# A change to a kernel

A Trainium2 kernel in raw Bass. Each change is traced through the code before it is run; then its result is given, and at the end why.

## The inputs

From the reference program:

~~~python
kernel_name = 'mk_seq_postln_d1_jaxref_r8_d91f28'
~~~

The reference program's inputs, by name, type and shape:

~~~text
L0_attn_x: float32 [8, 512, 256]
L0_attn_w_qkv: float32 [256, 768]
L0_attn_w_out: float32 [256, 256]
L0_ffn_gate_w: float32 [16, 256]
L0_ffn_gate_b: float32 [16]
L0_ffn_w1: float32 [16, 176, 256]
L0_ffn_b1: float32 [16, 176]
L0_ffn_w2: float32 [16, 256, 176]
L0_ffn_b2: float32 [16, 256]
L0_ffn_w3: float32 [16, 176, 256]
L0_ffn_b3: float32 [16, 176]
L0_ffn_ws1: float32 [352, 256]
L0_ffn_bs1: float32 [352]
L0_ffn_ws2: float32 [256, 352]
L0_ffn_bs2: float32 [256]
L0_ffn_ws3: float32 [352, 256]
L0_ffn_bs3: float32 [352]
~~~

## The kernel

This version passes the check below. Parts that the changes do not touch are left out, as marked.

~~~python
from contextlib import ExitStack
import numpy as np
import concourse.bass as bass
from concourse import mybir
P = 128
B, S, D = 8, 512, 256
HEADS, HD = 16, 16
E, H, HS, TOP_K = 16, 176, 352, 6
KD = D // P
QT = S // P
GH = 4
NG = HEADS // GH
SUBS = 8
STACK = 6 * HD
SHIFT_ROWS = 3
Q_BLOCKS = (0, 0, 0, 1, 1, 2)
K_BLOCKS = (0, 1, 2, 0, 1, 0)
# ... lines 18 to 46 left out
ST_BANKS, SM_BANKS = 2, 3
assert SF % ST_BANKS == 0
SCORE_FILLS = (
    [(3, (h,)) for h in range(4)] + [(2, (h,)) for h in range(4)] + [(1, (0, 1)), (1, (2, 3)), (0, (0, 1, 2, 3))]
)
FILLS_OF_SUB = [
    [2, 1, 2, 2, 0, 2, 0, 2],
    [2, 1, 2, 1, 1, 2, 0, 2],
    [2, 1, 2, 1, 1, 2, 0, 2],
# ... lines 56 to 62 stand in the diff
}
REST_AT = {(0, 2): 0, (0, 3): 1, (0, 6): 2, (0, 7): 3}
PARTS_AT = {(0, 3): 0, (0, 4): 1, (0, 7): 2, (1, 0): 3}
SUM_AT = {(1, 4): 0, (1, 6): 1}
STATS_AT = {(1, 5): 0, (1, 6): 1}
INVERSE_AT = (1, 7)
NORMALIZE_AT = {(2, 1): 0, (2, 2): 1}
ROUTE_AT = {(3, 1): 0, (3, 2): 1, (3, 4): 2, (3, 5): 3, (3, 6): 4}
SOFTMAX_AT = (3, 2)
# ... lines 72 to 81 left out
MAXIMA_AHEAD = [
    [1, 2, 2, 1, 2, 2, 0, 0],
    [1, 1, 2, 0, 2, 2, 0, 0],
    [1, 2, 2, 1, 1, 2, 0, 2],
    [1, 2, 2, 1, 1, 2, 0, 0],
]
PROBS_AHEAD = [
    [2, 2, 2, 2, 1, 2, 1, 2],
    [2, 2, 2, 2, 1, 2, 1, 2],
# ... lines 91 to 100 stand in the diff
SCATTERS_AT.update({(1, s): 1 for s in (2, 3, 4, 5)})
SCATTERS_AT.update({(2, s): 1 for s in (0, 1, 2, 3, 6, 7)})
SCATTERS_AT.update({(3, s): 2 if s in (2, 4, 6) else 1 for s in range(SUBS)})
RANK_AT = (0, 0)
ROWS_TILE = 1
FIRST_W_AT = {(0, 4): 0, (1, 0): 1, (1, 4): 2, (2, 0): 3, (2, 4): 4, (3, 0): 5}
EPILOGUE_AT = {2: "t0", 3: "t1", 5: "p0", 6: "p1", 9: "x0", 10: "x1", 12: "r", 15: "d"}
INVERSE_TILE, NORMALIZE_TILE, SOFTMAX_TILE, STORE_X1_TILE, RANK_TILE = 7, 8, 13, 11, 16
TABLE_TILES, FIRST_W_BEHIND_TABLES = (17, 18, 20), 17
# ... lines 110 to 124 left out
def key_of(stage, g=None):
    return [k for k in MISC if MISC[k] == stage and g in (None, k[0])][0]
def has(b, g, stage):
    first, last = isinstance(b, int) and b == 0, isinstance(b, int) and b == B - 1
    if first and stage in BATCH_BEFORE:
        return False
    return not (last and (stage in NEXT_BATCH or (stage == "m" and g == NG - 1)))
MISC_FIRST = [k for k in MISC if has(0, k[0], MISC[k])]
def fill_of(n, b=1):
    return n % 2, (b - 1) * (len(MISC) // 2) + (n + 1) // 2
def fill_no(b, key):
    if isinstance(b, int) and b == 0:
        return fill_of(len(PROLOGUE) + MISC_FIRST.index(key) + 1)
    keys = list(MISC)
    if isinstance(b, int) and b == B - 1:
        keys = [k for k in keys if has(b, k[0], MISC[k])]
    return fill_of(len(PROLOGUE) + len(MISC_FIRST) + keys.index(key) + 1, b)
FILLS_BEFORE_EPILOGUE = (
    len(PROLOGUE) + len(MISC_FIRST) + (B - 2) * len(MISC) + len([k for k in MISC if has(B - 1, k[0], MISC[k])])
)
assert len(MISC) % 2 == 0
def epilogue_fill(stage):
    return fill_of(FILLS_BEFORE_EPILOGUE + EPILOGUE.index(stage) + 1)
def postln_layer(nc, xT, x, wqk, wv, wo, gw, gb, ws, we, b13, b2s, out):
# ... lines 149 to 154 left out
    def sem(name):
        return ctx.enter_context(nc.semaphore(name))
    def sb(name, shape, dt=fp32, where=ctx):
        return where.enter_context(nc.sbuf_tensor(name, shape, dt))
    def sa(name, shape, dt=fp32):
        return sb(name, shape, dt, phase_a)
    with ctx:
# ... lines 162 to 182 left out
        stack_q, stack_k = [None, None], [None, None]
        stack_q[0] = sa("stack_q0", [P, HEADS, S], bf16)
        stack_k[0] = sa("stack_k0", [P, HEADS, S], bf16)
        parts = [[sa(f"{n}_{p}", [P, 2, S], bf16) for p in ("h", "m", "l")] for n in ("q", "k")]
        rest = sa("rest", [P, 2, S])
# ... lines 188 to 191 left out
        stack_q[1] = sa("stack_q1", [P, HEADS, S], bf16)
        stack_k[1] = sa("stack_k1", [P, HEADS, S], bf16)
        probs = [sa(f"probs{kt}", [P, GH, S - P * kt]) for kt in range(QT)]
        values = [sa(f"values{n}", [P, QT, HEADS, 32]) for n in range(2)]
# ... lines 196 to 222 left out
        before = sa("before", [P, P], bf16)
# ... lines 224 to 271 left out
        x1T_late = [sb(f"x1T_late{n}", [P, 2, KD, HT_TOK], f32r) for n in range(HALVES - HC1 - 2)]
        fin_stats = sb("fin_stats", [P, HALVES, HALF, 6])
        fin_mv = sb("fin_mv", [P, HALVES, HALF, 2])
        fin_var = sb("fin_var", [P, HALVES, HALF])
        fin_rstd = sb("fin_rstd", [P, HALVES, HALF])
        fin_shift = sb("fin_shift", [P, HALVES, HALF])
        psum = ctx.enter_context(nc.psum_tensor("psum", [P, 8, S], fp32))
        st = [psum[:, n, :] for n in range(ST_BANKS)]
        sm = [psum[:, n, :] for n in (2, 4, 5)]
# ... lines 281 to 287 stand in the diff
        ht_ps = [psum[:, n, :] for n in (3, 7)]
        tables_ps = psum[:, 3, :]
        wqk_loaded = sem("wqk_loaded")
        w_loaded = sem("w_loaded")
        gw_loaded = sem("gw_loaded")
        xT_loaded = sem("xT_loaded")
        xres_loaded = sem("xres_loaded")
        cleared = sem("cleared")
        ones_set = sem("ones_set")
        consts = sem("consts")
        w_hi_done = sem("w_hi_done")
        w_lo_done = sem("w_lo_done")
        xT_hi_done = sem("xT_hi_done")
        xT_lo_done = sem("xT_lo_done")
        misc_full = [sem(f"misc_full{n}") for n in range(2)]
        misc_free = [sem(f"misc_free{n}") for n in range(2)]
# ... lines 304 to 310 stand in the diff
        shift_loaded = sem("shift_loaded")
        st_full = sem("st_full")
        exp_done = sem("exp_done")
        mask_done = sem("mask_done")
        pv_done = sem("pv_done")
        attn_T_done = sem("attn_T_done")
        rows_full = sem("rows_full")
        rows_used = sem("rows_used")
        recip_done = sem("recip_done")
# ... lines 320 to 397 left out
            body(0, True, False)
            with eng.Fori(0, BLOCKS // UNROLL - 2) as turn:
                body(UNROLL * turn + UNROLL, False, False)
            body(BLOCKS - UNROLL, False, True)
        @block.sync
        def _(sp):
            sp.dma_start(wqk_raw, wqk).then_inc(wqk_loaded, 16)
            sp.dma_start(xT_raw[:], xT[0]).then_inc(xT_loaded, 16)
            sp.dma_start(wv_raw, wv).then_inc(w_loaded, 16)
# ... lines 407 to 421 stand in the diff
                    sp.dma_start(
                        stack_q[par][STACK + j:STACK + j + 1, GH * g:GH * g + GH, :], shift_parts[gpar][j][:]
                    ).then_inc(shift_loaded, 16)
            def iteration(b, par):
                last = isinstance(b, int) and b == LAST
                first = isinstance(b, int) and b == 0
                if not last:
                    sp.wait_ge(xT_lo_done, b + 2)
                    sp.dma_start(xT_raw[:], xT[b + 2]).then_inc(xT_loaded, 16)
# ... lines 431 to 433 left out
                if not last:
                    if not first:
                        sp.wait_ge(st_full, SF * NG * b)
                    load_stack(b + 1, 1 - par, 0)
                load_shift(4 * b + 1, par, 1, 1)
                if last:
                    load_w(3)
                if not last:
                    load_stack(b + 1, 1 - par, 1)
                load_shift(4 * b + 2, par, 0, 2)
# ... lines 444 to 449 left out
                load_shift(4 * b + 3, par, 1, 3)
# ... lines 451 to 453 left out
                if not first:
                    store_x1(b - 1, 1 - par)
                if not last:
                    load_shift(4 * b + 4, 1 - par, 0, 0)
# ... lines 458 to 463 left out
                if i >= 2:
                    sp.wait_ge(wt_lo, i - 1)
                if i < ST:
                    sp.dma_start(w_raw[i % 2][:, 0:6 * P], ws[i]).then_inc(wt_loaded[i % 2], 16)
                else:
                    sp.dma_start(w_raw[i % 2][:], we[W_ORDER[i - ST]]).then_inc(wt_loaded[i % 2], 16)
            def load_x1T(hc, buf, loaded):
                sp.wait_ge(x1_stored, STORED * (hc // 2 + 2))
# ... lines 472 to 478 stand in the diff
                load_w(1)
                load_x1T(0, X1T[0], x1T_loaded[0])
                load_x1T(1, X1T[1], x1T_loaded[1])
            def store_pads():
                sp.wait_ge(pad_rows_done, 1)
                for e in range(0, E, 4):
                    rows = nc.values_load_multi_w_load_instructions(
                        pad_rows[0:1, e:e + 4], engines=[mybir.EngineType.SP], min_val=0, max_val=UNUSED_ROW,
# ... lines 487 to 514 left out
            def load_final(i):
                rows = slice(i * HT_TOK, i * HT_TOK + HT_TOK)
                for dst, src in ((fin_x, x1_d), (fin_z, z_d)):
                    sp.dma_start(dst[i][:], src[rows].rearrange("(q p) d -> p q d", p=P)).then_inc(fin_loaded[i], 16)
            def store_final(k):
                i = FINAL_ORDER[k]
                sp.wait_ge(fin_done, k + 1)
                sp.dma_start(out[i // 2, :, 2 * (i % 2):2 * (i % 2) + 2, :], fin_x[i][:]).then_inc(out_stored, 16)
            table = tables[:].rearrange("o q j -> o (q j)")
# ... lines 524 to 539 stand in the diff
            sp.wait_ge(small_loaded, 32)
            late = T_ALL + P - HC1 * HT_TOK
            sp.dma_start(z_d[HC1 * HT_TOK:T_ALL + P].rearrange("(q p) d -> p q d", p=P),
                         b2_rows[:].unsqueeze(1).to_broadcast([P, late // P, D])).then_inc(z_set, 16)
            sp.dma_start(x1_d[T_ALL:T_ALL + P], b2_rows[:]).then_inc(z_set, 16)
            sp.wait_ge(cleared, CLEARED)
            sp.wait_ge(consts, CONSTS)
            sp.dma_start(xs_d[UNUSED_ROW:UNUSED_ROW + P, :], pad_block[:]).then_inc(pad_stored, 16)
            for b in range(B):
# ... lines 549 to 553 left out
            for n, buf in enumerate(x1T_late):
# ... lines 555 to 563 left out
        def _(pe):
            def fill(no, banks=shared):
                bank, count = no
                pe.wait_ge(misc_free[bank], count - 1)
                return banks[bank], misc_full[bank]
            def three_pass(dst, lhs, rhs):
                n = 0
                for k in range(KD):
                    for a, b in PARTS3:
                        last = nc.tensor.matmul(dst, lhs(a, k), rhs(b, k), start=n == 0, stop=n == 3 * KD - 1)
                        n += 1
                return last
            def scores_for_max(G, par, g, f):
                n = FILLS * G + f
                bank = n % SM_BANKS
# ... lines 579 to 582 left out
                for i, h in enumerate(heads):
                    head = GH * g + h
                    dst = sm[bank][:, i * width:(i + 1) * width]
                    nc.tensor.matmul(dst, stack_q[par][0:STACK, head, qt * P:qt * P + P],
                                     stack_k[par][0:STACK, head, 0:width], start=True, stop=False)
                    last = nc.tensor.matmul(dst[:, width - P:width], ident_bf[:], causal[:], start=False, stop=True)
                last.then_inc(sm_full, 1)
            def scores(G, par, g, s):
                for f in PROB_FILLS_OF_SUB[s]:
                    kt, heads = PROB_FILLS[f]
                    n = SF * G + f
                    if not (isinstance(n, int) and n < ST_BANKS):
                        pe.wait_ge(exp_done, n - (ST_BANKS - 1))
                    width = S - kt * P
                    for i, h in enumerate(heads):
                        head = GH * g + h
                        last = nc.tensor.matmul(st[f % ST_BANKS][:, i * width:(i + 1) * width],
                                                stack_k[par][0:STACK + SHIFT_ROWS, head, kt * P:kt * P + P],
                                                stack_q[par][0:STACK + SHIFT_ROWS, head, kt * P:S],
                                                start=True, stop=True)
                    last.then_inc(st_full, 1)
            def attend(G, par, g, kt):
                if kt == 0 and not (isinstance(G, int) and G == 0):
                    pe.wait_ge(rows_used, G)
                pe.wait_ge(mask_done, 4 * G + (kt + 1))
                for j in range(GH):
                    last = nc.tensor.matmul(ov[32 * j:32 * j + 32, kt * P:S], values[par][:, kt, GH * g + j, :],
# ... lines 610 to 612 left out
            def project_qk(misc, full, nb, tile):
                if tile == 0:
                    pe.wait_ge(xT_lo_done, nb + 1)
                three_pass(misc, lambda a, k: WQK[a][:, k, tile, :], lambda b, k: XT[b][:, k, :]).then_inc(
                    full, 1)
            def project_v(misc, full, f):
                for j in range(2):
                    qt = 2 * f + j
                    last = three_pass(misc[:, j * D:j * D + D], lambda a, k: XT[a][:, k, qt * P:qt * P + P],
                                      lambda b, k: WV[b][:, k, :])
                last.then_inc(full, 1)
            def transpose_max(misc, full, G, gpar):
                pe.wait_ge(sm_free, FILLS * G + FILLS)
                nc.tensor.transpose(misc[0:E, 0:P], rowmax[gpar][:].rearrange("p h q -> p (h q)"), ident[:]).then_inc(
# ... lines 627 to 632 left out
            def transpose_rows(misc, full, src, k):
                for qt in range(QT):
                    last = nc.tensor.transpose(misc[:, qt * P:qt * P + P], src[:, qt, k * P:k * P + P], ident[:])
                last.then_inc(full, 1)
            def project_out(misc, full, t, f):
                pe.wait_ge(t_lo_done, 4 * t + 2)
                for j in range(2):
                    qt = 2 * f + j
                    last = three_pass(misc[:, j * D:j * D + D],
# ... lines 642 to 644 left out
            def route(misc, full, t):
                pe.wait_ge(t_lo_done, 4 * t + 4)
                for qt in range(QT):
                    dst = misc[:, 2 * E * qt:2 * E * qt + 2 * E]
                    for k in range(KD):
                        nc.tensor.matmul(dst, t_hi[:, k, qt * P:qt * P + P], GW[:, k, :], start=k == 0, stop=False)
                    for k in range(KD):
                        last = nc.tensor.matmul(dst[:, 0:E], t_lo[:, k, qt * P:qt * P + P], GW[:, k, 0:E],
                                                start=False, stop=k == KD - 1)
                last.then_inc(full, 1)
            def rank(misc, full, t):
                pe.wait_ge(router_step, STEPS_R * (t + 1))
                nc.tensor.matmul(misc[:, 0:QT * E], before[:], chosen[:].rearrange("p q e -> p (q e)"), start=True,
                                 stop=False, skip_group_check=True)
                for qt in range(QT):
                    if qt < QT - 1:
                        nc.tensor.matmul(misc[:, (qt + 1) * E:QT * E], ones_bf[:],
                                         chosen[:, qt, :].unsqueeze(1).to_broadcast([P, QT - 1 - qt, E]),
                                         start=False, stop=False, skip_group_check=True)
                    last = nc.tensor.matmul(misc[:, QT * E:QT * E + E], ones_bf[:], chosen[:, qt, :], start=False,
                                            stop=qt == QT - 1, skip_group_check=True)
                last.then_inc(full, 1)
            def misc_stage(b, g, stage, bank, tp=0):
                misc, full = bank
                if stage in QK:
                    project_qk(misc, full, b + 1, QK.index(stage))
                elif stage[0] == "v":
                    project_v(misc, full, int(stage[1]))
                elif stage == "m":
                    transpose_max(misc, full, 4 * b + (g + 1), (g + 1) % 2)
                elif stage[0] == "t":
                    if stage == "t0":
                        pe.wait_ge(rows_used, NG * b)
                    transpose_rows(misc, full, attn, int(stage[1]))
                elif stage[0] == "p":
                    project_out(misc, full, b - 1, int(stage[1]))
                elif stage[0] == "x":
                    if stage == "x0":
                        pe.wait_ge(x1_done, 2 * b)
                    transpose_rows(misc, full, x1p[tp], int(stage[1]))
                elif stage == "r":
                    route(misc, full, b - 1)
                else:
                    rank(misc, full, b - 1)
            def iteration(b, par):
# ... lines 690 to 696 stand in the diff
                        for step in PE_ORDER[g][s]:
                            if step == "P":
# ... lines 699 to 705 stand in the diff
                                if s in ATTEND_AT:
                                    attend(G - 1, par if g else 1 - par, (g - 1) % NG, ATTEND_AT[s])
                                if s == ROWS_AT:
                                    transpose_out(G - 1)
                            if step == "A" and s == ATTEND_FIRST_AT:
                                attend(G, par, g, 0)
                            if step == "M" and stage and has(b, g, stage):
                                misc_stage(b, g, stage, fill(fill_no(b, (g, s))), 1 - par)
            pe.wait_ge(consts, CONSTS)
            for _ in range(WARM_UP):
                nc.tensor.matmul(ov[:, 0:P], ident[:], ident[:], start=True, stop=True)
            for n, stage in enumerate(PROLOGUE[:-1]):
                if stage in ("q0", "v0"):
# ... lines 719 to 725 stand in the diff
                    if (G, f) == (1, 1):
                        for bank in range(2):
                            pe.wait_ge(misc_free[bank], 3)
                        transpose_max(*fill(fill_of(len(PROLOGUE))), 0, 0)
            pe.wait_ge(ones_set, 2)
            pe.wait_ge(w_lo_done, 4)
            for b in range(B):
                iteration(b, b % 2)
            def epilogue(t):
# ... lines 735 to 758 left out
            def shared_down(T):
# ... lines 760 to 765 left out
                for j in range(HALF):
                    for m, (a, b) in enumerate(PARTS3):
# ... lines 768 to 821 left out
            def blocks(j0, first, last):
# ... lines 823 to 855 left out
            by_blocks(pe, blocks)
# ... lines 857 to 869 left out
        def _(act):
            def copy(dst, src, scale=1.0):
                return nc.scalar.activation(dst, src, ACT.Copy, scale=scale)
            def probabilities(G, fills):
                for f in fills:
# ... lines 875 to 877 left out
                    if not (isinstance(G, int) and G == 0):
# ... lines 879 to 882 left out
            def split_w(i):
# ... lines 884 to 901 left out
                if i < ST:
                    copy(W[0][:, i], w_raw[i % 2][:, 0:6 * P].rearrange("p (s n) -> p s n", s=6)).then_inc(wt_hi, 1)
                else:
                    if i == ST:
                        act.wait_ge(mask_set, 3)
                    copy(w_all[:, e, 0, 0:W2_AT], w_raw[i % 2][:, 0:W2_AT])
                    copy(w_all[:, e, 0, W2_AT:W_COLS], w_raw[i % 2][:, W2_AT:W_COLS], row_mask[:, 0:1]).then_inc(
                        wt_hi, 1)
            def split_x(nb):
                act.wait_ge(xT_loaded, 16 * (nb + 1))
                copy(XT[0][:], xT_raw[:]).then_inc(xT_hi_done, 1)
            def transposed(misc, k):
                copy(t_hi[:, k, :], misc)
                return copy(t_raw[:, k, :], misc)
            def misc_stage(b, g, stage, no, misc=None):
                t = b - 1
                if stage in ("p0", "p1", "r", "d"):
                    return
                bank, count = no
                act.wait_ge(misc_full[bank], count)
                if misc is None:
# ... lines 923 to 935 stand in the diff
                    dst = values[(b + 1) % 2 if isinstance(b, int) else g][:, 2 * f:2 * f + 2, :, 0:HD]
                    copy(dst, misc.rearrange("p (q h d) -> p q h d", q=2, h=HEADS)).then_inc(misc_free[bank], 1)
                elif stage == "m":
                    G = 4 * b + (g + 1)
                    if not (isinstance(G, int) and G == 0):
                        act.wait_ge(shift_step, 3 * G)
                    if not (isinstance(G, int) and G < 2):
                        act.wait_ge(shift_loaded, 48 * (G - 1))
                    copy(shift_parts[(g + 1) % 2][0][:], misc[0:E, 0:P], -1.0)
                    copy(shift[:], misc[0:E, 0:P], -1.0).then_inc(misc_free[bank], 1)
                elif stage[0] == "t":
                    k = int(stage[1])
                    if k == 0:
                        act.wait_ge(x1_stored, STORED * (t + 1))
                    transposed(misc, k).then_inc(misc_free[bank], 1)
                elif stage[0] == "x":
                    k = int(stage[1])
                    act.wait_ge(t_lo_done, 4 * t + (k + 1))
# ... lines 954 to 960 stand in the diff
                    act.wait_ge(recip_done, G)
                copy(attn_T[:], ov).then_inc(attn_T_done, 1)
            def router_softmax(t):
                act.wait_ge(router_step, STEPS_R * t + 3)
                nc.scalar.activation(expo[:], logits[:], ACT.Exp).then_inc(router_exp, 1)
            def iteration(b, par):
                whole = isinstance(b, int)
                for g in range(NG):
                    G = 4 * b + g
                    for s in range(SUBS):
# ... lines 971 to 974 left out
                        if stage and has(b, g, stage):
                            misc_stage(b, 1 - par if stage[0] == "v" else g, stage, fill_no(b, (g, s)))
# ... lines 977 to 986 left out
            copy(WQK[0][:].rearrange("p k t m -> p (k t m)"), wqk_raw).then_inc(w_hi_done, 1)
            split_x(0)
            act.wait_ge(w_loaded, 32)
            copy(WV[0][:].rearrange("p k n -> p (k n)"), wv_raw).then_inc(w_hi_done, 1)
            copy(WO[0][:].rearrange("p k n -> p (k n)"), wo_raw).then_inc(w_hi_done, 1)
            act.wait_ge(gw_loaded, 32)
            copy(GW[:, :, 0:E], gw_raw[:]).then_inc(w_hi_done, 1)
            for n, stage in enumerate(PROLOGUE[:-1]):
                misc_stage(-1, 0, stage, fill_of(n + 1), PROLOGUE_BANKS[n])
            split_x(1)
            misc_stage(-1, 3, "m", fill_of(len(PROLOGUE)))
# ... lines 998 to 1015 left out
            def high(T):
# ... lines 1017 to 1019 left out
                copy(h_hi[T % 2][:], hidden[T % 2][:]).then_inc(h_hi_done, 1)
            def high_x(j0, k, early):
# ... lines 1022 to 1024 left out
                copy(xb_hi[k % 2][:], xt_ps[k % 2][:, 0:D].rearrange("p (d t) -> p d t", d=KD)).then_inc(x_hi_done, 1)
            def high_h(j0, k, early):
# ... lines 1027 to 1031 left out
                copy(hb_hi[k % 2][0:HK], ht_ps[k % 2][0:HK, 0:D].rearrange("p (d t) -> p d t", d=KD)).then_inc(
# ... lines 1033 to 1038 left out
            def weigh(j0, k, early):
# ... lines 1040 to 1046 left out
                nc.scalar.activation(y_sb[k % 4][:], y_ps[k % 2][:, 0:D], ACT.Copy,
                                     scale=combine[:, k:k + 1]).then_inc(y_out, 1)
            def blocks(j0, first, last):
# ... lines 1050 to 1057 left out
            def normalized(m):
                i = FINAL_ORDER[m]
                act.wait_ge(fin_shift_done, m // 2 + 1)
                for q in range(HALF):
                    last = nc.scalar.activation(fin_x[i][:, q, :], fin_x[i][:, q, :], ACT.Identity,
                                                bias=fin_shift[:, m, q:q + 1], scale=fin_rstd[:, m, q:q + 1])
# ... lines 1064 to 1099 left out
            by_blocks(act, blocks)
# ... lines 1101 to 1118 left out
        def _(dve):
            def split_w(i):
                dve.wait_ge(wt_hi, i + 1)
                if i < ST:
                    nc.vector.tensor_tensor(W[1][:, i],
                                            w_raw[i % 2][:, 0:6 * P].rearrange("p (s n) -> p s n", s=6),
                                            W[0][:, i].bitcast(fp32), ALU.subtract).then_inc(wt_lo, 1)
                else:
                    e = W_ORDER[i - ST]
                    nc.vector.tensor_tensor(w_all[:, e, 1, :], w_raw[i % 2][:], w_all[:, e, 0, :].bitcast(fp32),
                                            ALU.subtract).then_inc(wt_lo, 1)
# ... lines 1130 to 1145 left out
            def normalize(buf, done, tiles=range(QT)):
                for qt in tiles:
                    last = nc.vector.tensor_scalar(buf[:, qt, 0:D], buf[:, qt, 0:D], mean_var[:, qt, 0:1],
                                                   rstd[:, qt:qt + 1], ALU.subtract, ALU.mult)
                last.then_inc(done, 1)
            def misc_stage(b, tp, stage, no):
                t = b - 1
                if stage[0] == "p":
                    f = int(stage[1])
                    bank, count = no
                    dve.wait_ge(misc_full[bank], count)
                    if f == 0:
                        dve.wait_ge(xres_loaded, 16 * (t + 1))
                        if not (isinstance(t, int) and t < 2):
                            dve.wait_ge(scattered[tp], (t - tp) * (8 * SCATTERS))
                    nc.vector.tensor_tensor(x1p[tp][:, 2 * f:2 * f + 2, 0:D],
                                            banks_of(b)[bank].rearrange("p (q d) -> p q d", q=2),
                                            x_res[:, 2 * f:2 * f + 2, :], ALU.add).then_inc(misc_free[bank], 1)
            def attn_stats(b, tp, f, no):
                dve.wait_ge(misc_free[no[0]], no[1])
                layer_norm_stats(x1p[tp], f, ln_step, 4 * (b - 1))
            def banks_of(b):
                return shared_late if isinstance(b, int) and b == B else shared
# ... lines 1169 to 1175 stand in the diff
                    xT_lo_done, 1)
            def split_shift(G, gpar, no, step):
                high, mid, low = shift_parts[gpar]
                if step == 0:
                    dve.wait_ge(misc_free[no[0]], no[1])
                    nc.vector.tensor_tensor(shift_rest[:], shift[:], high[:], ALU.subtract).then_inc(shift_step, 1)
                elif step == 1:
                    dve.wait_ge(shift_step, 3 * G + 1)
                    nc.vector.tensor_copy(mid[:], shift_rest[:]).then_inc(shift_step, 1)
                else:
                    dve.wait_ge(shift_step, 3 * G + 2)
                    nc.vector.tensor_tensor(low[:], shift_rest[:], mid[:], ALU.subtract).then_inc(shift_step, 1)
            def rows_recip(G):
                dve.wait_ge(rows_full, G + 1)
                rows = ov.rearrange("p (q h c) -> p q h c", q=QT, h=GH)
                nc.vector.reciprocal(recip[:], rows[:, :, :, HD]).then_inc(recip_done, 1)
            def norm_rows(G, g):
                dve.wait_ge(recip_done, G + 1)
                rows = ov.rearrange("p (q h c) -> p q h c", q=QT, h=GH)
                dst = attn[:, :, g * GH * HD:(g + 1) * GH * HD]
                nc.vector.tensor_tensor(dst.rearrange("p q (h d) -> p q h d", h=GH), rows[:, :, :, 0:HD],
                                        recip[:].unsqueeze(3).to_broadcast([P, QT, GH, HD]),
                                        ALU.mult).then_inc(rows_used, 1)
            def route(t, tp, no, part):
                base = STEPS_R * t
                if part == 0:
# ... lines 1202 to 1205 left out
                    nc.vector.tensor_tensor(logits[:], rows[:, :, 0:E], logit_lo[:], ALU.add).then_inc(
                        misc_free[no[0]], 1)
                elif part == 1:
                    dve.wait_ge(misc_free[no[0]], no[1])
                    nc.vector.reduce_max(top[:], logits[:], AX.X).then_inc(router_step, 1)
                    dve.wait_ge(router_step, base + 2)
                    nc.vector.tensor_tensor(logits[:], logits[:], top[:].unsqueeze(2).to_broadcast([P, QT, E]),
                                            ALU.subtract).then_inc(router_step, 1)
                elif part == 2:
# ... lines 1215 to 1221 left out
                elif part == 3:
# ... lines 1223 to 1231 left out
                else:
# ... lines 1233 to 1238 left out
                    if not (isinstance(t, int) and t < 2):
# ... lines 1240 to 1245 left out
            def rank(t, tp, no):
                bank, count = no
                full = banks_of(t + 1)[bank]
                dve.wait_ge(misc_full[bank], count)
# ... lines 1250 to 1252 left out
                nc.vector.tensor_tensor(carry[:], full[:, QT * E:QT * E + E], carry[:], ALU.add).then_inc(
                    misc_free[bank], 1)
# ... lines 1255 to 1261 left out
                nc.vector.tensor_scalar(index[tp][:].rearrange("p (q k) -> p q k", q=QT), top_place[:, :, 0:TOP_K],
                                        1.0, None, ALU.subtract).then_inc(index_done, 1)
            def expert_rows(no):
                dve.wait_ge(misc_free[no[0]], no[1])
                nc.vector.tensor_scalar(pad_rows[:], carry[0:1, :], 1.0, None, ALU.subtract).then_inc(pad_rows_done, 1)
# ... lines 1267 to 1298 left out
            def iteration(b, par):
                whole = isinstance(b, int)
                for g in range(NG):
                    G = 4 * b + g
                    for s in range(SUBS):
# ... lines 1304 to 1306 left out
                        if shifts:
                            split_shift(G + 1, (g + 1) % 2, fill_no(b, key_of("m", g)), 2 * SHIFT_AT[g, s])
# ... lines 1309 to 1312 left out
                        if shifts and SHIFT_AT[g, s] == 0:
                            split_shift(G + 1, (g + 1) % 2, fill_no(b, key_of("m", g)), 1)
                        if s == RECIP_AT and not first_group:
                            rows_recip(G - 1)
                        if (g, s) == RANK_AT and not (whole and b < 2):
                            rank(b - 2, par, fill_no(b - 1, key_of("d")))
                        if not (whole and b == 0):
                            if (g, s) in SUM_AT:
                                stage = f"p{SUM_AT[g, s]}"
                                misc_stage(b, 1 - par, stage, fill_no(b, key_of(stage)))
                            if (g, s) in STATS_AT:
                                f = STATS_AT[g, s]
                                attn_stats(b, 1 - par, f, fill_no(b, key_of(f"p{f}")))
                            if (g, s) in NORMALIZE_AT:
                                f = NORMALIZE_AT[g, s]
                                dve.wait_ge(rstd_step, 2 * b)
                                normalize(x1p[1 - par], x1_done, (2 * f, 2 * f + 1))
                            if (g, s) in ROUTE_AT:
                                route(b - 1, 1 - par, fill_no(b, key_of("r")), ROUTE_AT[g, s])
# ... lines 1332 to 1335 left out
                        if (g, s) in REST_AT and not (whole and b == LAST):
                            tile = REST_AT[g, s]
                            rest_of(b + 1, tile, fill_no(b, key_of(QK[tile])))
                        if (g, s) == LOW_X_AT and not (whole and b == LAST):
                            low_x_of(b + 2)
            def epilogue(t):
                if t == 0:
                    rank(LAST - 1, 1 - LAST % 2, fill_no(LAST, key_of("d")))
# ... lines 1344 to 1355 left out
                if stage == "r":
                    for part in range(2):
                        route(LAST, LAST % 2, no, part)
                if t == SOFTMAX_TILE:
                    for part in range(2, 5):
                        route(LAST, LAST % 2, no, part)
# ... lines 1362 to 1369 left out
            def ones(n):
                rows = stack_k[n][STACK:STACK + SHIFT_ROWS, :, :].rearrange("p h t -> p (h t)").bitcast(fp32)
# ... lines 1372 to 1378 left out
            for n, ((hi, lo), raw, names) in enumerate(
# ... lines 1380 to 1382 left out
                nc.vector.tensor_tensor(lo[:].rearrange(names), raw, hi[:].bitcast(fp32).rearrange(names),
                                        ALU.subtract).then_inc(w_lo_done, 1)
                if n == 0:
                    dve.wait_ge(xT_hi_done, 1)
                    nc.vector.tensor_tensor(XT[1][:], xT_raw[:], XT[0][:].bitcast(fp32), ALU.subtract).then_inc(
                        xT_lo_done, 1)
            dve.wait_ge(w_hi_done, 4)
            nc.vector.tensor_tensor(GW[:, :, E:2 * E], gw_raw[:], GW[:, :, 0:E].bitcast(fp32),
                                    ALU.subtract).then_inc(w_lo_done, 1)
# ... lines 1392 to 1398 stand in the diff
            nc.vector.tensor_tensor(row_mask[:], scan_ones[:, 0:1], ident[:, BIAS_AT + 1:BIAS_AT + 2],
                                    ALU.subtract).then_inc(mask_set, 1)
            dve.wait_ge(mask_set, 2)
            nc.vector.tensor_tensor(row_mask[:], row_mask[:], ident[:, BIAS_AT + 3:BIAS_AT + 4],
                                    ALU.subtract).then_inc(mask_set, 1)
            ones(1)
            for G in range(2):
                for f in range(FILLS):
                    maxima(G, G, f, G)
                    if G == 1 and f in (2, 3, 4):
                        split_shift(0, 0, fill_of(len(PROLOGUE)), f - 2)
# ... lines 1410 to 1417 left out
            def low(T):
                dve.wait_ge(h_hi_done, T + 1)
                nc.vector.tensor_tensor(h_lo[T % 2][:], hidden[T % 2][:], h_hi[T % 2][:].bitcast(fp32),
                                        ALU.subtract).then_inc(h_lo_done, 1)
# ... lines 1422 to 1427 left out
            def low_x(j0, k, early):
                dve.wait_ge(x_hi_done, j0 + (k + 1))
                nc.vector.tensor_tensor(xb_lo[k % 2][:], xt_ps[k % 2][:, 0:D].rearrange("p (d t) -> p d t", d=KD),
                                        xb_hi[k % 2][:].bitcast(fp32), ALU.subtract).then_inc(x_lo_done, 1)
            def low_h(j0, k):
                dve.wait_ge(hb_hi_done, j0 + (k + 1))
                nc.vector.tensor_tensor(hb_lo[k % 2][0:HK], ht_ps[k % 2][0:HK, 0:D].rearrange("p (d t) -> p d t", d=KD),
                                        hb_hi[k % 2][0:HK].bitcast(fp32), ALU.subtract).then_inc(hb_lo_done, 1)
# ... lines 1436 to 1445 left out
            def blocks(j0, first, last):
# ... lines 1447 to 1494 left out
            by_blocks(dve, blocks)
# ... lines 1496 to 1513 left out
        def _(pool):
# ... lines 1515 to 1520 left out
            def split_x(nb):
                pool.wait_ge(xT_hi_done, nb + 1)
                nc.gpsimd.tensor_tensor(XT[1][:], xT_raw[:], XT[0][:].bitcast(fp32), ALU.subtract).then_inc(
                    xT_lo_done, 1)
            def misc_stage(b, g, stage, no):
                t = b - 1
                if stage[0] in "tx":
                    k = int(stage[1])
                    pool.wait_ge(misc_free[no[0]], no[1])
# ... lines 1530 to 1538 stand in the diff
                pool.wait_ge(ready, 4 * c + 4)
                settle(pool, passed_pool)
                nc.gpsimd.tensor_scalar(var_eps[:, tiles], mean_var[:, tiles, 1], EPS, None, ALU.add).then_inc(
                    step, 1)
                pool.wait_ge(step, 2 * c + 1)
                nc.gpsimd.tensor_tensor(rstd[:, tiles], var_eps[:, tiles], half_neg[:, tiles], ALU.pow).then_inc(
                    step, 1)
            def iteration(b, par):
                whole = isinstance(b, int)
                for g in range(NG):
                    G = 4 * b + g
                    for s in range(SUBS):
# ... lines 1551 to 1555 left out
                        if stage and has(b, g, stage):
                            misc_stage(b, g, stage, fill_no(b, (g, s)))
                        if (g, s) in PARTS_AT and not (whole and b == LAST):
                            last_part(b + 1, PARTS_AT[g, s])
                        if (g, s) in SCATTERS_AT and not (whole and b < 2):
                            done = sum(SCATTERS_AT[k] for k in SCATTERS_AT if k < (g, s))
                            for n in range(done, done + SCATTERS_AT[g, s]):
                                scatter(b - 2, par, n)
# ... lines 1564 to 1574 left out
            for n in range(2):
                nc.gpsimd.memset(values[n][:, :, :, HD:32], 0.0).then_inc(cleared, 1)
# ... lines 1577 to 1586 left out
            for n in range(2):
                nc.gpsimd.memset(values[n][:, :, :, HD:HD + 1], 1.0).then_inc(consts, 1)
# ... lines 1589 to 1613 left out
            def low(T):
                pool.wait_ge(h_hi_done, T + 1)
                nc.gpsimd.tensor_tensor(h_lo[T % 2][:], hidden[T % 2][:], h_hi[T % 2][:].bitcast(fp32),
                                        ALU.subtract).then_inc(h_lo_done, 1)
# ... lines 1618 to 1641 left out
            def blocks(j0, first, last):
# ... lines 1643 to 1655 left out
            by_blocks(pool, blocks)
# ... lines 1657 to 1665 left out
                    low(T)
                if m == 0:
                    final_sum(0)
                    final_sum(1)
                if m >= 2 and m % 2 == 0:
                    final_inverse((m - 2) // 2)
                if m + 2 < HALVES:
                    final_sum(m + 2)
            final_inverse(HALVES // 2 - 1)
# ... lines 1675 to 1682 stand in the diff
    padded = np.zeros((ST * P, D), np.float32)
    for n, (w, bias) in enumerate((("L0_ffn_ws1", "L0_ffn_bs1"), ("L0_ffn_ws3", "L0_ffn_bs3"))):
        padded[0:HS] = f[w]
        ws[:, :, 2 * n:2 * n + 2, :] = padded.reshape(ST, P, KD, P).transpose(0, 3, 2, 1)
        column = np.zeros(ST * P, np.float32)
        column[0:HS] = f[bias]
        b13[:, n, :] = column.reshape(ST, P).T
    padded[0:HS] = f["L0_ffn_ws2"].T
    ws[:, :, 4:6, :] = padded.reshape(ST, P, KD, P)
    we = np.zeros((E, P, W_COLS), np.float32)
    for n, name in enumerate(("L0_ffn_w1", "L0_ffn_w3")):
        w = f[name].transpose(0, 2, 1).reshape(E, KD, P, H)
        for k in range(KD):
            we[:, :, k * UP + n * H:k * UP + n * H + H] = w[:, k]
    w2 = f["L0_ffn_w2"].transpose(0, 2, 1).reshape(E, KD, HK, D)
# ... lines 1698 to 1703 left out
    return {
        "xT": np.concatenate([x, x[:1]]).reshape(B + 1, S, KD, P).transpose(0, 3, 2, 1),
        "x": x.reshape(B, QT, P, D).transpose(0, 2, 1, 3),
        "wqk": wqk,
        "wv": wv,
        "wo": f["L0_attn_w_out"].reshape(KD, P, D).transpose(1, 0, 2).reshape(P, KD * D),
        "gw": f["L0_ffn_gate_w"].T.reshape(KD, P, E).transpose(1, 0, 2),
# ... lines 1711 to 1716 left out
def kernel(**inputs):
# ... lines 1718 to 1728 left out
    return np.ascontiguousarray(got.transpose(0, 2, 1, 3)).reshape(B, S, D)
~~~

## The check

Each version is built for the chip and then run in the instruction-level simulator with its race detector on. The run must end, and the outputs must be finite and agree with the reference within bounds. A version can fail by a data race, a semaphore race, a deadlock, NaN or inf, wrong values, a read of memory that it has not written, or a refusal by the build. The simulator fills memory that was never written with NaN and refuses most reads of bytes that still belong to an earlier tile.

## Change 1, to the kernel above

~~~diff
--- before.py
+++ after.py
@@ -56,7 +56,7 @@
     [2, 1, 2, 1, 1, 2, 1, 1],
 ]
 MISC = {
-    (0, 0): "m", (0, 1): "q0", (0, 2): "q1", (0, 3): "v0", (0, 4): "v1", (0, 5): "k0", (0, 6): "k1", (0, 7): "t0",
+    (0, 0): "m", (0, 1): "q0", (0, 2): "k0", (0, 3): "v0", (0, 4): "v1", (0, 5): "q1", (0, 6): "k1", (0, 7): "t0",
     (1, 1): "t1", (1, 2): "m", (1, 4): "p0", (1, 5): "p1",
     (2, 1): "m", (2, 4): "x0", (2, 5): "x1",
     (3, 0): "m", (3, 1): "r", (3, 7): "d",
@@ -91,10 +91,10 @@
     [1, 2, 1, 2, 1, 2, 1, 2],
     [2, 0, 2, 0, 1, 2, 1, 2],
 ]
-NEXT_BATCH = ("q0", "q1", "k0", "k1", "v0", "v1")
+NEXT_BATCH = ("q0", "k0", "q1", "k1", "v0", "v1")
 QK = NEXT_BATCH[:4]
 BATCH_BEFORE = ("t0", "t1", "p0", "p1", "x0", "x1", "r", "d")
-PROLOGUE = ["q0", "q1", "k0", "k1", "v0", "v1", "m"]
+PROLOGUE = ["q0", "k0", "q1", "k1", "v0", "v1", "m"]
 EPILOGUE = list(BATCH_BEFORE)
 WARM_UP = 9
 SCATTERS_AT = {(0, 1): 1, (0, 4): 1, (0, 6): 1}
@@ -281,7 +281,7 @@
         ov = psum[:, 6, :]
         shared = [psum[:, n, :] for n in (3, 7)]
         shared_late = [psum[:, n, :] for n in (6, 7)]
-        PROLOGUE_BANKS = [psum[:, n, :] for n in (0, 1, 2, 3, 6, 7)]
+        PROLOGUE_BANKS = [psum[:, n, :] for n in (2, 0, 1, 3, 6, 7)]
         uv_ps = [psum[:, n, :] for n in range(2)]
         y_ps = [psum[:, 4 + n, :] for n in range(2)]
         xt_ps = [psum[:, n, :] for n in (2, 6)]
@@ -304,7 +304,7 @@
         rest_done = sem("rest_done")
         part_m_done = sem("part_m_done")
         part_l_done = sem("part_l_done")
-        stack_loaded = sem("stack_loaded")
+        stack_loaded = [sem(f"stack_loaded{n}") for n in range(2)]
         sm_full = sem("sm_full")
         sm_free = sem("sm_free")
         shift_step = sem("shift_step")
@@ -407,15 +407,20 @@
             sp.dma_start(wo_raw, wo).then_inc(w_loaded, 16)
             sp.dma_start(gw_raw[:], gw).then_inc(gw_loaded, 16)
             sp.dma_start(gate_b[:], gb).then_inc(gw_loaded, 16)
-            def load_stack(nb, par, n):
-                dst, blocks = ((stack_q[par], Q_BLOCKS), (stack_k[par], K_BLOCKS))[n]
-                bank, count = fill_no(nb - 1, key_of(QK[2 * n + 1]))
-                for part, (ready, value) in enumerate(((misc_free[bank], count), (part_m_done, 4 * nb + 2 * n + 2),
-                                                       (part_l_done, 4 * nb + 2 * n + 2))):
+            def load_stack(nb, par, half):
+                stacks = ((stack_q[par], Q_BLOCKS), (stack_k[par], K_BLOCKS))
+                for n, part in ((0, 0), (1, 0), (0, 1), (0, 2), (1, 1), (1, 2)):
+                    tile = 2 * half + n
+                    bank, count = fill_of(tile + 1) if nb == 0 else fill_no(nb - 1, key_of(QK[tile]))
+                    ready, value = ((misc_free[bank], count), (part_m_done, 4 * nb + tile + 1),
+                                    (part_l_done, 4 * nb + tile + 1))[part]
+                    dst, blocks = stacks[n]
                     sp.wait_ge(ready, value)
                     for j in range(len(blocks)):
                         if blocks[j] == part:
-                            sp.dma_start(dst[j:STACK:STACK // HD, :, :], parts[n][part][:]).then_inc(stack_loaded, 16)
+                            sp.dma_start(
+                                dst[j:STACK:STACK // HD, half * HEADS // 2:(half + 1) * HEADS // 2, :],
+                                parts[n][part][:, half, :]).then_inc(stack_loaded[half], 16)
             def load_shift(G, par, gpar, g):
                 sp.wait_ge(shift_step, 3 * G + 3)
                 for j in range(SHIFT_ROWS):
@@ -472,7 +477,8 @@
                 sp.dma_start(buf[:].rearrange("p n k t -> p (n k) t").bitcast(fp32), x1T_of(hc)).then_inc(loaded, 16)
             def load_first_chunk():
                 sp.wait_ge(part_l_done, 4 * B)
-                sp.wait_ge(stack_loaded, 192 * B)
+                for half in range(2):
+                    sp.wait_ge(stack_loaded[half], 192 * B)
                 sp.wait_ge(xT_lo_done, B + 1)
                 sp.wait_ge(st_full, SF * NG * LAST + 1)
                 load_w(0)
@@ -524,16 +530,8 @@
             sp.sem_inc(x1_stored, STORED)
             sp.dma_start(bias[:], b13).then_inc(small_loaded, 16)
             sp.dma_start(b2_rows[:], b2s).then_inc(small_loaded, 16)
-            for n, (dst, blocks) in enumerate(((stack_q[0], Q_BLOCKS), (stack_k[0], K_BLOCKS))):
-                for bank in range(2):
-                    sp.wait_ge(misc_free[bank], n + 1)
-                for part, ready in enumerate((None, part_m_done, part_l_done)):
-                    if ready:
-                        sp.wait_ge(ready, 2 * n + 2)
-                    for j in range(6):
-                        if blocks[j] == part:
-                            sp.dma_start(dst[j:STACK:STACK // HD, :, :], parts[n][part][:]).then_inc(
-                                stack_loaded, 16)
+            for half in range(2):
+                load_stack(0, 0, half)
             sp.wait_ge(xT_lo_done, 1)
             sp.dma_start(xT_raw[:], xT[1]).then_inc(xT_loaded, 16)
             load_shift(0, 0, 0, 0)
@@ -690,7 +688,9 @@
                 whole = isinstance(b, int)
                 for g in range(NG):
                     G = 4 * b + g
-                    pe.wait_ge(stack_loaded, 192 * (b + 1))
+                    pe.wait_ge(stack_loaded[g // 2], 192 * (b + 1))
+                    if g == 0:
+                        pe.wait_ge(stack_loaded[1], 192 * (b + 1))
                     pe.wait_ge(shift_loaded, 48 * (G + 1))
                     for s in range(SUBS):
                         stage = MISC.get((g, s))
@@ -699,7 +699,7 @@
                                 scores(G, par, g, s)
                             if step in "FG" and not (whole and 4 * b + g + 2 >= NG * B):
                                 if g == 2 and s == 0 and step == "F":
-                                    pe.wait_ge(stack_loaded, 192 * (b + 2))
+                                    pe.wait_ge(stack_loaded[0], 192 * (b + 2))
                                 for f in fills_of(g, s)[:1] if step == "F" else fills_of(g, s)[1:]:
                                     scores_for_max(G + 2, par if g < 2 else 1 - par, (g + 2) % NG, f)
                             if step == "A" and not (whole and b == 0 and g == 0):
@@ -719,7 +719,7 @@
                     pe.wait_ge(w_hi_done, 1 if stage == "q0" else 2)
                     pe.wait_ge(w_lo_done, 1 if stage == "q0" else 2)
                 misc_stage(-1, 3, stage, (PROLOGUE_BANKS[n], misc_full[(n + 1) % 2]))
-            pe.wait_ge(stack_loaded, 192)
+            pe.wait_ge(stack_loaded[0], 192)
             for G in range(2):
                 for f in range(FILLS):
                     scores_for_max(G, 0, G, f)
@@ -923,13 +923,13 @@
                     misc = shared[bank]
                 if stage in QK:
                     tile = QK.index(stage)
-                    scale = 0.25 if tile < 2 else 1.0
+                    scale = 0.25 if tile % 2 == 0 else 1.0
                     m = 4 * (b + 1) + tile
-                    if tile == 0 and not (isinstance(b, int) and b == -1):
-                        act.wait_ge(stack_loaded, 192 * (b + 1))
+                    if tile % 2 == 0 and not (isinstance(b, int) and b == -1):
+                        act.wait_ge(stack_loaded[tile // 2], 192 * (b + 1))
                     if not (isinstance(m, int) and m < 2):
                         act.wait_ge(part_l_done, m - 1)
-                    copy(parts[tile // 2][0][:, tile % 2, :], misc, scale)
+                    copy(parts[tile % 2][0][:, tile // 2, :], misc, scale)
                     copy(rest[:, tile % 2, :], misc, scale).then_inc(misc_free[bank], 1)
                 elif stage[0] == "v":
                     f = int(stage[1])
@@ -954,7 +954,7 @@
                     transposed(misc, k).then_inc(misc_free[bank], 1)
             def middle_part(nb, tile):
                 act.wait_ge(rest_done, 4 * nb + (tile + 1))
-                copy(parts[tile // 2][1][:, tile % 2, :], rest[:, tile % 2, :]).then_inc(part_m_done, 1)
+                copy(parts[tile % 2][1][:, tile // 2, :], rest[:, tile % 2, :]).then_inc(part_m_done, 1)
             def read_attn(G):
                 act.wait_ge(pv_done, 4 * G + 4)
                 if not (isinstance(G, int) and G == 0):
@@ -1169,7 +1169,7 @@
             def rest_of(nb, tile, no):
                 dve.wait_ge(misc_free[no[0]], no[1])
                 nc.vector.tensor_tensor(rest[:, tile % 2, :], rest[:, tile % 2, :],
-                                        parts[tile // 2][0][:, tile % 2, :], ALU.subtract).then_inc(rest_done, 1)
+                                        parts[tile % 2][0][:, tile // 2, :], ALU.subtract).then_inc(rest_done, 1)
             def low_x_of(nb):
                 dve.wait_ge(xT_hi_done, nb + 1)
                 nc.vector.tensor_tensor(XT[1][:], xT_raw[:], XT[0][:].bitcast(fp32), ALU.subtract).then_inc(
@@ -1392,7 +1392,7 @@
             for tile in range(4):
                 rest_of(0, tile, fill_of(tile + 1))
                 dve.wait_ge(rest_done, tile + 1)
-                nc.vector.tensor_copy(parts[tile // 2][1][:, tile % 2, :], rest[:, tile % 2, :]).then_inc(
+                nc.vector.tensor_copy(parts[tile % 2][1][:, tile // 2, :], rest[:, tile % 2, :]).then_inc(
                     part_m_done, 1)
             dve.wait_ge(consts, CONSTS)
             dve.wait_ge(mask_set, 1)
@@ -1530,9 +1530,9 @@
                     nc.gpsimd.tensor_tensor(t_lo[:, k, :], t_raw[:, k, :], t_hi[:, k, :].bitcast(fp32),
                                             ALU.subtract).then_inc(t_lo_done, 1)
             def last_part(nb, tile):
-                part, half = parts[tile // 2], tile % 2
+                part, half = parts[tile % 2], tile // 2
                 pool.wait_ge(part_m_done, 4 * nb + (tile + 1))
-                nc.gpsimd.tensor_tensor(part[2][:, half, :], rest[:, half, :], part[1][:, half, :],
+                nc.gpsimd.tensor_tensor(part[2][:, half, :], rest[:, tile % 2, :], part[1][:, half, :],
                                         ALU.subtract).then_inc(part_l_done, 1)
             def inverse_std(ready, step, c):
                 tiles = slice(0, QT)
@@ -1675,8 +1675,8 @@
 def laid_out(i):
     f = {k: np.asarray(v) for k, v in i.items()}
     x = f["L0_attn_x"]
-    wqkv = f["L0_attn_w_qkv"].reshape(KD, P, 3, HEADS // 2, 2, HD)
-    wqk = wqkv[:, :, 0:2].transpose(1, 0, 2, 4, 5, 3).reshape(P, KD * 4 * P)
+    wqkv = f["L0_attn_w_qkv"].reshape(KD, P, 3, 2, HEADS // 2, HD)
+    wqk = wqkv[:, :, 0:2].transpose(1, 0, 3, 2, 5, 4).reshape(P, KD * 4 * P)
     wv = f["L0_attn_w_qkv"].reshape(KD, P, 3, D)[:, :, 2].transpose(1, 0, 2).reshape(P, KD * D)
     ws = np.zeros((ST, P, 6, P), np.float32)
     b13 = np.zeros((P, 2, ST), np.float32)
~~~

### Trace

1. The hunks in order:
- `MISC`: "q1" and "k0" swap places; (0,2) is now k0 and (0,5) is q1.
- `NEXT_BATCH`/`QK`/`PROLOGUE`: order becomes q0, k0, q1, k1.
- `PROLOGUE_BANKS`: (2, 0, 1, 3, 6, 7).
- `stack_loaded` becomes two semaphores, one per half.
- `load_stack` takes `half`, loads 8 heads per DMA and waits per tile.
- `load_first_chunk` waits both halves.
- SP prologue calls `load_stack(0, 0, half)`.
- PE: per-half waits at group start, at g == 2 and in the prologue.
- ACT: scale, stack wait and `parts` indexing.
- `middle_part`, `rest_of`, DVE prologue and `last_part`: `parts[tile % 2][..][:, tile // 2]`.
- `laid_out`: the column order of `wqk`.

2. Weight layout. `reshape(KD, P, 3, 2, HEADS // 2, HD)` gives axes KD, P, qkv, half, h', d. `transpose(1, 0, 3, 2, 5, 4)` gives P, KD, half, qk, d, h'. A tile is therefore 2*half + qk: 0 = q0, 1 = k0, 2 = q1, 3 = k1, which is the new `QK`. Within a tile, output partition is 8*d + h'. `project_qk` indexes `WQK[a][:, k, tile, :]` by `QK.index(stage)`, so stage and columns agree. Scale 0.25 falls on tiles 0 and 2, both q.

3. Does the DMA place the right head? The source `parts[n][part][:, half, :]` runs over (d, h', t), 128 x 512 elements. The destination `dst[j:STACK:6, half*8:(half+1)*8, :]` is 16 partitions x 8 heads x 512. `half * HEADS // 2` evaluates to 0 and 8, `(half + 1) * HEADS // 2` to 8 and 16. Both sides hold 65536 elements in the same order (d, head, t), with head = 8*half + h' as the reshape says. The destination partition comes from dim 0 alone; the source too. The old transfer had unequal side shapes as well ([16,16,512] against [128,2,512]), so the new pair [16,8,512] against [128,512] asks nothing of a new kind.

4. Counts. Over the six (n, part) pairs, `Q_BLOCKS` and `K_BLOCKS` each match six j, giving 12 DMAs and 192 per half and batch. The waits 192*(b+1), 192*(b+2) and 192*B fit each semaphore separately.

5. `nb == 0` in `load_stack`: would a symbolic nb mislead it? PE's printed batch loop and SP's are `for b in range(B)`, so nb is a Python integer. For nb = 0, `fill_of(1..4)` gives (bank, count) = (1,1), (0,1), (1,2), (0,2), matching ACT's `fill_of(n + 1)` for q0, k0, q1, k1. For nb > 0, `key_of(QK[tile])` yields (0,1), (0,2), (0,5), (0,6), the slots where ACT frees those stages.

6. Part readiness. Part 0 waits ACT's `misc_free`, whose increment rides on the later copy into `rest`, after the copy into part 0 on ACT's FIFO queue. Parts 1 and 2 wait `part_m_done` and `part_l_done` at 4*nb + tile + 1. Tiles are processed 0, 1, 2, 3 by `REST_AT` and `PARTS_AT`, unchanged. For nb = 0 the values are 1..4; for nb = 1, 5..8; for nb = 7, 29..32. The smaller value for q tiles names exactly the tile being read.

7. The `rest` slots. `rest[:, tile % 2, :]` is still written by alternation. ACT at m waits `part_l_done` >= m - 1, so tile m-2, the slot's last user, is finished in Pool. `last_part` now separates the indices: it reads `rest[:, tile % 2, :]` and `part[1][:, half, :]`. Tile 1: slot 1, k, half 0. Tile 2: slot 0, q, half 1. ACT, DVE and Pool use the same pair.

8. Overwriting `parts` while a stack DMA reads it. In batch b, ACT waits `stack_loaded[0]` >= 192*(b+1) at tile 0 and `stack_loaded[1]` at tile 2. Each half's semaphore covers q and k DMAs, so tiles 1 and 3 behind on the same queue are covered. Middle parts come from ACT later still, and Pool's low parts wait on `part_m_done`, which follows. b = -1 has no earlier reader.

9. Could an unfinished batch be counted by the next batch's DMAs on the same semaphore? The Trainium skill's DMA page warns that two in-flight DMAs sharing one semaphore can fill each other's count. Batch b+1, half h, starts only after tile 2h's `misc_free`, which ACT gives after seeing 192*(b+1) on that same semaphore. Batch b is complete there, so the wait cannot be met by mixed increments. Inside a half only the full 192 is waited for.

10. PE readers. Group g uses heads 4g..4g+3, so half g // 2. `scores(G)` at g = 0, 1 reads half 0; at 2, 3 half 1: the group wait matches. `scores_for_max(G + 2)` at g = 0 and 1 reads half 1 of batch b: the extra wait at g == 0 on `stack_loaded[1]` covers both. At g = 2 and 3 it reads half 0 of batch b+1: `stack_loaded[0]` >= 192*(b+2) at s = 0. In the prologue G = 0, 1 read half 0 only, waited at 192. Half 1's DMAs may still run, into other heads' columns.

11. Overwriting the stacks. `load_stack(b + 1, 1 - par, 0)` still follows `sp.wait_ge(st_full, SF * NG * b)`, all scores of batch b-1. PE matmuls complete in order, per the skill's TensorE page, so the maxima matmuls before them are done too. Half 1 is later on the same SP queue.

12. Prologue banks. q0 sits in bank 2, which the first `scores_for_max` writes. PE waits `stack_loaded[0]` >= 192 first, which needs q0's and k0's `misc_free`, so ACT has read bank 2. With the old order, tile 1 would have left the needed reader elsewhere; here banks 2 and 0 are the drained ones. Bank 1 holds q1 and `st` uses banks 0 and 1; iteration 0 waits `stack_loaded[1]` >= 192 at g == 0, which needs tile 2's read. k1 in bank 3 and v1 in bank 7 are released by `misc_free[bank]` >= 3 before `transpose_max`. v0 in bank 6 is released by the same wait, ahead of any `attend`.

13. Deadlock? SP at half 0 needs stages at (0,1), (0,2) and parts through (0,4); then `load_shift(4b+1)`; then half 1 needs parts through (1,0). These times equal the earlier ones. PE at g = 0 needs half 1 of batch b, issued in iteration b-1. At g = 2 it needs half 0 of b+1, whose producers lie in g = 0. ACT's tile waits concern batch b, already complete when PE passed g == 0. No cycle. In the prologue, ACT's tile 2 needs only Pool's tile 0; the Pool prologue lines are left out, but their count is what ACT's unchanged `m - 1` wait relied on.

14. `load_first_chunk` waits both halves at 1536 before reusing space. One semaphore is added and no SBUF.

15. Forecast: a pass. The riskiest access is half 1 being read by `scores_for_max` during groups 0 and 1, closed by `pe.wait_ge(stack_loaded[1], 192 * (b + 1))`; next is bank 2 in the prologue, closed by `pe.wait_ge(stack_loaded[0], 192)`. The residual doubt lies in left-out lines.

Verdict before the run: it passes the check (chance of passing: 88 in 100).

### Result

The version passed the check. It also gave the right result on a Trainium2 chip.

## Why change 1 passed

A near version failed with a data race:

~~~text
PsumBankConflict: PSUM bank conflict (core 0): PE WRITE(psum) and the earlier Activation READ(psum) both use PSUM bank 2, partitions 0-31, and nothing orders them: the earlier instruction is Activation instruction #11 and engine PE is only synchronized with Activation instructions through #9.
Prior Instruction I-8251 : ACT Activation out=[dt.float32@rest_set:[[1024, 128], [1, 512]]] in=[dt.float32@psum_set+1024:[[4096, 128], [1, 512]], 0, 0.25, 0] func=ActivationFunctionType.Copy  update:S[misc_free1]++1
[cut]
~~~

From that version to this one:

~~~diff
--- before.py
+++ after.py
@@ -282,5 +282,5 @@
         shared = [psum[:, n, :] for n in (3, 7)]
         shared_late = [psum[:, n, :] for n in (6, 7)]
-        PROLOGUE_BANKS = [psum[:, n, :] for n in (0, 1, 2, 3, 6, 7)]
+        PROLOGUE_BANKS = [psum[:, n, :] for n in (2, 0, 1, 3, 6, 7)]
         uv_ps = [psum[:, n, :] for n in range(2)]
         y_ps = [psum[:, 4 + n, :] for n in range(2)]
~~~

The easiest place to break is PSUM bank 2 in the prologue. The first `scores_for_max` fill writes `sm[0]`, which is bank 2, after only `pe.wait_ge(stack_loaded[0], 192)`. Under the per-half scheme that semaphore needs tiles 0 and 1 (q0, k0) alone. SP reaches those DMAs through `fill_of(tile + 1)`, so the wait guarantees that ACT has drained the banks of those two tiles and no others.

`PROLOGUE_BANKS` of `(2, 0, 1, 3, 6, 7)` puts q0 in bank 2 and k0 in bank 0. ACT has therefore finished reading bank 2. q1 sits in bank 1, next written as an `st` bank in iteration 0, after `pe.wait_ge(stack_loaded[1], 192 * (b + 1))`.

The near version kept `(0, 1, 2, 3, 6, 7)`, leaving q1 in bank 2. Its message shows this: the Activation reads `psum_set+1024`, scales by 0.25, writes slot 0 of `rest` and increments `misc_free1`, which fits tile 2. PE is ordered only through Activation #9, and the read is #11. By the printed lines, #9 is likely k0's last copy. The PE writer is not named beyond its bank; it is likely the first `scores_for_max`.

The deciding rule is in the message: two engines may not use one bank and partitions unordered. The Trainium skill's PSUM page also makes bank and quadrant the unit to guard.

The trace in hindsight. Step 12 decided it: it found that bank 2 is rewritten after a wait covering only q0 and k0, and matched it to the banks.

Step 12 also has one false sentence: "With the old order, tile 1 would have left the needed reader elsewhere". With the old bank tuple and the new stage order, tile 1 (k0) is in bank 1, and the reader left in bank 2 is tile 2 (q1), which the near run confirms.

Step 15 ranked this bank second, behind the `stack_loaded[1]` wait.

The recounted numbers hold: 12 DMAs and 192 per half and batch, 1536 at the end, part counts 29 to 32 for batch 7. Step 13 rested on left-out Pool prologue lines; the pass settles that doubt for the simulator, and the chip run gave the right result.

To carry over. When one completion wait is split into per-half waits, check each buffer or PSUM bank that the old full wait also happened to free, and confirm that the narrower wait still covers its last reader before the next writer.
